# A change to a kernel

A Trainium2 kernel in raw Bass. Each change is traced through the code before it is run; then its result is given, and at the end why.

## The inputs

From the reference program:

~~~python
kernel_name = 'mk_gnn_preln_d4_gnn_r32_98f1df'
~~~

The reference program's inputs, by name, type and shape:

~~~text
x: float32 [50000, 64]
src: int32 [50000]
dst: int32 [50000]
edge_attr_64: float32 [50000, 64]
edge_weight: float32 [50000]
edge_weight1: float32 [50000, 1]
L0_gnn_W_f: float32 [192, 64]
L0_gnn_b_f: float32 [64]
L0_gnn_W_s: float32 [192, 64]
L0_gnn_b_s: float32 [64]
L1_gnn_W1: float32 [129, 64]
L1_gnn_b1: float32 [64]
L1_gnn_W2: float32 [64, 64]
L1_gnn_b2: float32 [64]
L2_gnn_W1l: float32 [64, 320]
L2_gnn_b1l: float32 [320]
L2_gnn_W1r: float32 [64, 320]
L2_gnn_b1r: float32 [320]
L2_gnn_att1: float32 [5, 64]
L2_gnn_bias1: float32 [64]
L2_gnn_W2l: float32 [64, 320]
L2_gnn_b2l: float32 [320]
L2_gnn_W2r: float32 [64, 320]
L2_gnn_b2r: float32 [320]
L2_gnn_att2: float32 [5, 64]
L2_gnn_bias2: float32 [64]
L2_gnn_Wfc: float32 [64, 64]
L2_gnn_bfc: float32 [64]
L3_gnn_W: float32 [64, 64]
L3_gnn_b: float32 [64]
L3_gnn_gamma: float32 [64]
L3_gnn_beta: float32 [64]
~~~

## The kernel

This version passes the check below. Parts that the changes do not touch are left out, as marked.

~~~python
from contextlib import ExitStack
import concourse.bass as bass
from concourse import mybir
F32 = mybir.dt.float32
BF16 = mybir.dt.bfloat16
I32 = mybir.dt.int32
ALU = mybir.AluOpType
ACT = mybir.ActivationFunctionType
AX = mybir.AxisListType
ds = bass.ds
P = 128
N = 50000
E = 50000
C = 64
H = 5
HC = H * C
TILES = 392
FULL = N // P
REST = N - FULL * P
BLK = 4
# ... lines 21 to 29 left out
GRP = 14
# ... lines 31 to 36 left out
SCAN_T = 25
SCAN_G = 16
SCAN_W = SCAN_G * P
SP_ROWS = SCAN_T * H
SLOPE = 0.2
# ... lines 42 to 47 left out
class Phase(ExitStack):
# ... lines 49 to 51 left out
    def sem(self, name):
        self.sems.append(self.nc.alloc_semaphore(name))
        return self.sems[-1]
# ... lines 55 to 59 left out
def wide(ap, axis, n):
    ap = ap.unsqueeze(axis)
    shape = list(ap.shape)
    shape[axis] = n
    return ap.broadcast_to(shape)
def loop(eng, n, body, peel=1):
    for j in range(peel):
        body(j, j == 0)
    with eng.Fori(peel, n) as i:
        body(i, False)
def need(eng, sem, count):
    if not (isinstance(count, int) and count <= 0):
        eng.wait_ge(sem, count)
class Chain:
    def __init__(self, eng, sem):
        self.eng, self.sem, self.n = eng, sem, 0
    def __call__(self, ins):
        self.n += 1
        ins.then_inc(self.sem, 1)
        self.eng.wait_ge(self.sem, self.n)
def build(nc, io, out):
    top = ExitStack()
    with top:
        def sb(name, shape, dt=F32, ctx=top):
            return ctx.enter_context(nc.sbuf_tensor(name, shape, dt))
        def dram(name, shape, dt=F32):
            return nc.dram_tensor(name, shape, dt, kind="Internal").ap()
        h_d = dram("h_d", (TILES * P, C))
# ... lines 88 to 90 left out
        x_d = dram("x_d", (TILES * P, C))
        al_d = dram("al_d", (4 * H, SCAN_T * SCAN_W))
        rest_d = dram("rest_d", (P, TILES + EXTRA, C))
        near_d = dram("near_d", (P, TILES + 1, C))
# ... lines 95 to 97 left out
        acc3 = acc[:, 0:(TILES + 1) * C].rearrange("p (b c) -> p b c", c=C)
        acc_h = acc[:, :].rearrange("p (b c) -> p b c", c=C + H)
        deg_in = sb("deg_in", [P, TILES + 1, 1])
        deg_out = sb("deg_out", [P, TILES])
# ... lines 102 to 115 left out
        eps = sb("eps", [P, 1])
# ... lines 117 to 161 left out
def setup(nc, io, S):
    acc, acc3, ident, ones, iota_n, iota_b = (S[k] for k in ("acc", "acc3", "ident", "ones", "iota_n", "iota_b"))
    dstf, rel, src_i, dst_i, gate = (S[k] for k in ("dstf", "rel", "src_i", "dst_i", "gate"))
    lo_i, extra_i, extra_n, extra_lo, eps, dst_d = (S[k] for k in ("lo_i", "extra_i", "extra_n", "extra_lo", "eps", "dst_d"))
    with Phase(nc) as ctx:
        def sb(name, shape, dt=F32):
            return ctx.enter_context(nc.sbuf_tensor(name, shape, dt))
        def sem(name):
            return ctx.sem((name))
# ... lines 171 to 184 left out
        square = sb("square", [P, TILES])
# ... lines 186 to 227 left out
        for g in range(2):
# ... lines 229 to 240 left out
            for s, side in enumerate("lr"):
                bias = w[f"L2_gnn_b{n}{side}"]
# ... lines 243 to 275 left out
        with nc.Block() as block:
            @block.sync
            def _(sp):
# ... lines 279 to 287 left out
                for b0 in range(0, FULL, 39):
                    sp.dma_start(acc3[:, b0:b0 + 39, :], io["x"][b0 * P:(b0 + 39) * P, :].rearrange("(b p) c -> p b c", p=P)).then_inc(s_x, 16)
                sp.dma_start(acc3[0:REST, FULL, :], io["x"][FULL * P:N, :]).then_inc(s_x, 16)
# ... lines 291 to 297 left out
                sp.dma_start(S["near_d"][:, TILES:TILES + 1, :], blank[:, :, 0:C]).then_inc(s_clean, 16)
# ... lines 299 to 305 left out
            def _(act):
                act.wait_ge(s_blank, 4)
                for dst, src in weights:
                    act.dma_start(dst, src).then_inc(s_weights, 16)
# ... lines 310 to 325 left out
            def _(dve):
# ... lines 327 to 330 left out
                nc.vector.memset(acc3[:, FULL:TILES + 1, :], 0.0).then_inc(s_blank, 1)
# ... lines 332 to 334 left out
                nc.vector.memset(eps[:, :], LN_EPS).then_inc(s_blank, 1)
# ... lines 336 to 371 left out
                chain(nc.vector.tensor_tensor(base[:, :], upto[:, :], more[:, :], ALU.subtract))
# ... lines 373 to 375 left out
                chain(nc.vector.tensor_tensor(hi[:, 0:TILES - 1], base[:, 1:TILES], base[:, 0:TILES - 1], ALU.subtract))
# ... lines 377 to 392 left out
                chain(nc.vector.scalar_tensor_tensor(out=upto[:, 0:EXTRA], in0=step[0:1, :], scalar=float(TILES), in1=a_of[0:1, :],
                                                     op0=ALU.add, op1=ALU.subtract))
# ... lines 395 to 406 left out
                for i in range(3):
                    chain(nc.vector.tensor_copy(cut_b[:, :], b0[:, :]))
                    chain(nc.vector.tensor_copy(cut[:, i, :], cut_b[:, :]))
                    chain(nc.vector.tensor_tensor(b0[:, :], b0[:, :], cut[:, i, :], ALU.subtract))
# ... lines 411 to 414 left out
                chain(nc.vector.tensor_copy(S["bias3"][:, :].rearrange("p (q c) -> p q c", q=2), wide(whole[:, :], 1, 2)))
                chain(nc.vector.tensor_reduce(bl_one[:, :], bl_col[:, :], AX.X, ALU.add))
                chain(nc.vector.scalar_tensor_tensor(out=S["gcol"][:, :], in0=bl_one[:, :], scalar=1.0 / H, in1=S["gcol"][:, :],
                                                     op0=ALU.mult, op1=ALU.add))
                for g in range(2):
                    chain(nc.vector.tensor_reduce(bl_sum[g][:, :], bl_row[g][:, :].rearrange("p (h c) -> p c h", h=H), AX.X, ALU.add))
                    chain(nc.vector.scalar_tensor_tensor(out=S["gbias"][g][:, :], in0=bl_sum[g][:, :], scalar=1.0 / H, in1=S["gbias"][g][:, :],
                                                         op0=ALU.mult, op1=ALU.add))
                for g in range(2):
# ... lines 424 to 431 left out
                    for to, of in ((0, 0), (2, 8), (4, 2), (6, 4), (8, 6)):
                        chain(nc.vector.tensor_reduce(S["acat"][g][:, NQ, to:to + 2], heads[:, of:of + 2, :], AX.X, ALU.add))
                    chain(nc.vector.tensor_tensor(att_h[g][:, 1, :], att_h[g][:, 1, :], att_h[g][:, 2, :], ALU.add))
                    chain(nc.vector.tensor_tensor(att_h[g][:, 1, :], att_h[g][:, 1, :], att_h[g][:, 0, :], ALU.mult))
                    chain(nc.vector.tensor_reduce(S["lin_b"][g][:, :], att_h[g][:, 1:2, :], AX.X, ALU.add))
# ... lines 437 to 440 left out
            def _(pe):
# ... lines 442 to 458 left out
                for n, left in enumerate((None, wide_diff)):
                    for c in range(4):
                        mm = nc.tensor.matmul(counted[:, n, :], ones[0:CT, :] if left is None else left[:, c, :], passed[:, c, :],
                                              start=(c == 0), stop=(c == 3))
                mm.then_inc(s_ends, 1)
                pe.wait_ge(s_rel, 1)
                for c in range(4):
# ... lines 466 to 492 stand in the diff
                if layer == 3:
# ... lines 494 to 578 stand in the diff
    with eng.Fori(0, (NB - LEAD) // UN) as i:
        for u in range(LEAD, LEAD + UN):
            body(i * UN + u, u, i)
def has(n, least):
    return not (isinstance(n, int) and n < least)
class NodeSums:
    def __init__(self, nc, S, ctx, name, width, more=None):
        self.nc, self.S, self.width, self.more = nc, S, width, more
        self.sums_to = S["acc_h"] if width == C + H else S["acc3"]
        self.hots = [ctx.enter_context(nc.sbuf_tensor(f"hot_{name}_{k}", [P, BLK, WIN * P], F32)) for k in range(2)]
        self.parts = [ctx.enter_context(nc.psum_tensor(f"part_{name}_{k}", [P, 2, WIN, MOVED], F32)) for k in range(2)]
        self.apart, self.hot_ready, self.summed, self.added = (ctx.sem(f"{n}_{name}") for n in ("apart", "hot_ready", "summed", "added"))
    def hot(self, act, n, k):
        need(act, self.summed, BLK * (n - 1))
        for t in range(BLK):
            ins = self.nc.scalar.activation(self.hots[k][:, t, :], self.S["iota_n"][:, :], ACT.Abs, scale=-1.0,
                                            bias=self.S["rel"][:, ds(n * BLK + t, 1)])
        ins.then_inc(self.apart, 1)
        act.wait_ge(self.apart, n + 1)
        self.nc.scalar.activation(self.hots[k][:, :, :], self.hots[k][:, :, :], ACT.Relu, scale=-1.0, bias=1.0).then_inc(self.hot_ready, 1)
# ... lines 599 to 611 left out
    def add(self, dve, n, los):
        for t in range(BLK):
# ... lines 614 to 618 left out
            ins = self.nc.vector.tensor_tensor(x, x, part[:, t % 2, :, 0:x.shape[2]], ALU.add)
            if self.more is not None:
                y = self.more[:, ds(los[t], WIN), :]
                ins = self.nc.vector.tensor_tensor(y, y, part[:, t % 2, :, C:self.width], ALU.add)
            ins.then_inc(self.added, 1)
class NearRows:
    def __init__(self, nc, S, ctx, name, table, z, z_used):
        self.nc, self.S, self.z, self.z_used = nc, S, z, z_used
        self.table = table
        def sb(n, shape, count, dt=F32):
            return [ctx.enter_context(nc.sbuf_tensor(f"{n}_{name}_{k}", shape, dt)) for k in range(count)]
# ... lines 630 to 642 left out
    def tiles(self, eng, i, row, most):
        return self.nc.values_load_multi_w_load_instructions(self.S["extra_i"][0:1, row, ds(i * RING - RING, RING)], engines=(eng.engine,),
                                                             min_val=0, max_val=most)[1]
    def fetch_rest(self, pool):
        def body(i):
            for k in range(RING):
                pool.wait_ge(self.left_ready[k], 2 * i)
                pool.wait_ge(self.rest_out[k], 16 * i)
                self.nc.gpsimd.tensor_tensor(self.spare[k][:, :], self.S["iota_p"][:, 0:1], self.S["iota_p"][:, 0:1], ALU.add).then_inc(self.asked[k], 1)
                self.nc.gpsimd.indirect_dma_start(out=self.rest[k], out_offset=None, in_=self.table[:, :],
                                                  in_offset=bass.IndirectOffsetOnAxis(ap=self.left[k][:, 0:1], axis=0)).then_inc(self.rest_in[k], 16)
        self.turns(pool, body)
    def mask_rest(self, dve):
        def body(i):
            a = self.tiles(dve, i, 0, TILES - 1)
# ... lines 658 to 669 left out
    def store_rest(self, sp):
        for k in range(RING):
            sp.sem_inc(self.rest_out[k], 16)
        def body(i):
            a = self.tiles(sp, i, 2, TILES + EXTRA - 1)
            for k in range(RING):
                sp.wait_ge(self.masked[k], i)
                sp.dma_start(self.S["rest_d"][:, ds(a[k], 1), :].rearrange("p a c -> p (a c)"), self.rest[k]).then_inc(self.rest_out[k], 16)
            for k in range(RING):
                sp.wait_ge(self.rest_out[k], 16 * i + 16)
# ... lines 680 to 689 left out
    def load(self, sp, n, u):
# ... lines 691 to 696 left out
        for t in range(BLK):
            sp.dma_start(self.near[k][:, t, :, :], self.S["near_d"][:, ds(los[t], WIN), :]).then_inc(self.near_in[k], 16)
# ... lines 699 to 701 left out
    def hot(self, dve, n, u, i):
        self.arrived(dve, u, i)
        need(dve, self.z_used, n - 1)
        for w in range(WIN):
            ins = self.nc.vector.tensor_scalar(self.hotT[u % 2][:, w, :], self.relb[u % RINGS][:, :], self.S["iota_p"][:, w:w + 1], None, ALU.is_equal)
        ins.then_inc(self.hotT_ready, 1)
# ... lines 708 to 732 left out
def gated_edges(nc, io, S):
    h_d, m_d, ident = S["h_d"], S["m_d"], S["ident"]
    m_rows = m_d.rearrange("(g b p) c -> g p b c", p=P, b=BLK)
    LAST_E = E - (NB - 1) * BLK * P
    with Phase(nc) as ctx:
        name = "e0"
        def sem(n):
            return ctx.sem(f"{n}_{name}")
        def ring(n, shape, count=RINGS):
            return [ctx.enter_context(nc.sbuf_tensor(f"{n}_{name}_{k}", shape, F32)) for k in range(count)]
        def ps(n, shape, count=2):
# ... lines 744 to 756 left out
        with nc.Block() as block:
            @block.gpsimd
            def _(pool):
                near.fetch_rest(pool)
                near.gather(pool, gathered)
# ... lines 762 to 826 left out
                def body(n, u, i):
                    turn(n, u, i)
                    if has(n, 2):
                        scatter(n - 2, u + UN - 2)
                    project(n, u)
# ... lines 832 to 835 left out
            def _(act):
# ... lines 837 to 843 left out
                def gates(n, u):
# ... lines 845 to 848 left out
                    nc.scalar.activation(by_half(ef[k]), pre[k][:, :, 0:2, 0:C], ACT.Exp, scale=-1.0).then_inc(f_step, 1)
                    act.wait_ge(s_step, 2 * n + 1)
                    nc.scalar.activation(ab[k][:, :, :], ab[k][:, :, :], ACT.Exp, scale=-1.0).then_inc(s_step, 1)
                    act.wait_ge(f_step, 2 * n + 1)
                    nc.scalar.activation(ef[k][:, :, :], ef[k][:, :, :], ACT.Ln, bias=1.0).then_inc(f_step, 1)
                    act.wait_ge(s_step, 2 * n + 2)
                    nc.scalar.activation(ln[k][:, :, :], ab[k][:, :, :], ACT.Ln, bias=1.0).then_inc(sg_ready, 1)
                    act.wait_ge(f_step, 2 * n + 2)
                    for t in range(BLK):
                        nc.scalar.activation(sg[k][:, t, :], ef[k][:, t, :], ACT.Exp, scale=-1.0,
                                             bias=S["gate"][:, ds(n * BLK + t, 1)]).then_inc(sg_ready, 1)
                def body(n, u, i):
                    copies(n, u)
                    if has(n, 1):
                        gates(n - 1, u + 1)
                        sums.hot(act, n - 1, (u + 1) % 2)
# ... lines 865 to 887 left out
                def body(n, u, i):
                    near.hot(dve, n, u, i)
                    if has(n, 4):
                        sums.add(dve, n - 4, sums.windows(dve, n - 4))
                    if has(n, 2):
                        message(n - 2, u)
                        finish_message(n - 2, u + UN - 2, i + (u - 2) // RINGS)
# ... lines 895 to 903 left out
def plain_edges(nc, io, S):
    h_d, m_d, ident = S["h_d"], S["m_d"], S["ident"]
# ... lines 906 to 908 left out
    with Phase(nc) as ctx:
        name = "e1"
        def sem(n):
            return ctx.sem(f"{n}_{name}")
        def ring(n, shape, count=RINGS, dt=F32):
            return [ctx.enter_context(nc.sbuf_tensor(f"{n}_{name}_{k}", shape, dt)) for k in range(count)]
        def one(n, shape, dt=F32):
            return ring(n, shape, 1, dt)[0]
        def ps(n, shape, count=2):
# ... lines 918 to 930 left out
        with nc.Block() as block:
            @block.gpsimd
            def _(pool):
                near.fetch_rest(pool)
                near.gather(pool, gathered)
# ... lines 936 to 1002 left out
                def body(n, u, i):
                    turn(n, u, i)
                    if has(n, 1):
                        second(n - 1, u + 1)
                        degrees(n - 1, u + 1)
                    if has(n, 2):
                        scatter(n - 2, u + UN - 2)
                    first_layer(n, u, i)
# ... lines 1011 to 1019 left out
            def _(act):
                def body(n, u, i):
# ... lines 1022 to 1029 left out
                    nc.scalar.activation(uT[k][:, :], uTp[k][:, :], ACT.Relu, bias=S["b1"][:, 0:1]).then_inc(uT_ready, 1)
# ... lines 1031 to 1033 left out
            def _(dve):
# ... lines 1035 to 1051 left out
                def digits(n, u):
                    need(dve, counted, n - 1)
                    for t in range(BLK):
                        at = ds(n * BLK + t, 1)
                        nc.vector.tensor_scalar(hot_lo[u % 2][:, t, :], S["iota_n"][:, 0:P], lof[:, at], None, ALU.is_equal)
                        ins = nc.vector.tensor_scalar(hot_hi[u % 2][:, t, :], S["iota_b"][:, :], hif[:, at], None, ALU.is_equal)
                    ins.then_inc(lo_hi, 1)
                def message(n, u, r):
                    dve.wait_ge(mp_ready, n + 1)
                    need(dve, m_out[u % RINGS], 16 * r)
                    nc.vector.tensor_tensor(m[u % RINGS][:, :, 0:C], mp[:, :, :], wide(S["b1b"][:, :], 1, BLK), ALU.add).then_inc(m_ready, 1)
                def body(n, u, i):
                    near.hot(dve, n, u, i)
                    digits(n, u)
                    if has(n, 1):
                        message(n - 1, u + UN - 1, i + (u - 1) // RINGS)
                    if has(n, 3):
                        sums.add(dve, n - 3, sums.windows(dve, n - 3))
# ... lines 1070 to 1076 left out
                nc.vector.tensor_copy(S["deg_out"][:, :], count[:, :])
# ... lines 1078 to 1098 left out
            def _(sp):
                def body(n, u, i):
                    k = u % RINGS
                    sp.wait_ge(gathered[k], 16 * BLK * (i + u // RINGS + 1))
                    sp.dma_start(m_rows[ds(n, 1)].rearrange("g p b c -> (g p) b c")[:, :, 0:C], z[k][:, :, 0:C]).then_inc(stored[k], 16)
                blocks(sp, body)
                for k in range(RINGS):
                    sp.wait_ge(stored[k], 16 * len(range(k, NB, RINGS)))
            @block.tensor
            def _(pe):
                pe.wait_ge(s_clear, 1)
                def body(n, u, i):
                    pe.wait_ge(gathered[u % RINGS], 16 * BLK * (i + u // RINGS + 1))
                    sums.multiply(pe, n, u % 2, z[u % RINGS])
                blocks(pe, body)
            @block.vector
            def _(dve):
                for k in range(RINGS):
                    nc.vector.memset(z[k][:, :, C:MOVED], 0.0)
                nc.vector.memset(S["acc"][:, :], 0.0).then_inc(s_clear, 1)
                dve.wait_ge(s_clear, 1)
                def body(n, u, i):
                    sums.add(dve, n, sums.windows(dve, n))
                blocks(dve, body)
            @block.scalar
            def _(act):
                def body(n, u, i):
                    sums.hot(act, n, u % 2)
                blocks(act, body)
def extra_pass(nc, S, which):
# ... lines 1129 to 1132 left out
    with Phase(nc) as ctx:
        name = f"r{which}"
        m = [ctx.enter_context(nc.sbuf_tensor(f"m_{name}_{k}", [P, width], F32)) for k in range(RING)]
        at = [ctx.enter_context(nc.sbuf_tensor(f"at_{name}_{k}", [P, 1], F32)) for k in range(RING)]
        hot = [ctx.enter_context(nc.sbuf_tensor(f"hot_{name}_{k}", [P, WIN * P], F32)) for k in range(RING)]
        part = [ctx.enter_context(nc.psum_tensor(f"part_{name}_{k}", [P, WIN, width], F32)) for k in range(RING)]
# ... lines 1139 to 1148 left out
        with nc.Block() as block:
            @block.sync
            def _(sp):
                for k in range(RING):
                    sp.sem_inc(summed[k], 1)
                def body(i):
                    a = load(sp, 0, i)
                    for k in range(RING):
                        sp.wait_ge(summed[k], i)
                        sp.dma_start(m[k][:, :], m_rows[ds(a[k], 1), :, 0:width].rearrange("a p c -> (a p) c")).then_inc(m_in[k], 16)
                all_turns(sp, body)
            @block.tensor
            def _(pe):
                def body(i):
                    for k in range(RING):
                        pe.wait_ge(hot_ready[k], i)
                        pe.wait_ge(m_in[k], 16 * i)
                        pe.wait_ge(added[k], i)
                        for w in range(WIN):
                            mm = nc.tensor.matmul(part[k][:, w, :], hot[k][:, w * P:(w + 1) * P], m[k][:, :], start=True, stop=True)
                        mm.then_inc(summed[k], 1)
                all_turns(pe, body)
            @block.vector
            def _(dve):
                for k in range(RING):
                    dve.sem_inc(added[k], 1)
                def body(i):
                    a, b = load(dve, 0, i), load(dve, 1, i)
                    for k in range(RING):
                        nc.vector.tensor_tensor(at[k][:, :], S["dstf"][:, ds(a[k], 1)], S["extra_lo"][:, ds(i * RING - RING + k, 1)],
                                                ALU.subtract).then_inc(at_ready[k], 1)
# ... lines 1180 to 1182 left out
                    for k in range(RING):
# ... lines 1184 to 1187 left out
                        ins = nc.vector.tensor_tensor(x, x, part[k][:, :, 0:x.shape[2]], ALU.add)
                        if more is not None:
                            y = more[:, ds(b[k], WIN), :]
                            ins = nc.vector.tensor_tensor(y, y, part[k][:, :, C:width], ALU.add)
                        ins.then_inc(added[k], 1)
                    dve.wait_ge(added[RING - 1], i + 1)
                all_turns(dve, body)
def attention_logits(nc, S, g):
    table = S["h_d"] if g == 0 else S["g_d"]
    ident, wcat, bcat, acat, lin_b = (S["ident"], *(S[n][g] for n in ("wcat", "bcat", "acat", "lin_b")))
    with Phase(nc) as ctx:
# ... lines 1199 to 1201 left out
        def sb(n, shape, count=2):
            return [ctx.enter_context(nc.sbuf_tensor(f"{n}_{name}_{k}", shape, F32)) for k in range(count)]
# ... lines 1204 to 1216 left out
        with nc.Block() as block:
            @block.gpsimd
            def _(pool):
                near.fetch_rest(pool)
                near.gather(pool, gathered)
# ... lines 1222 to 1277 left out
                def body(n, u, i):
                    turn(n, u, i)
                    if has(n, 1):
                        contract(n - 1, (u + 1) % 2)
                    project(n, u % 2)
# ... lines 1283 to 1286 left out
            def _(act):
                def body(n, u, i):
                    need(act, alp_ready, n - 1)
                    for q in range(3):
                        act.wait_ge(t_ready, NQ * n + q + 1)
                        nc.scalar.activation(leak[u % 2][:, q, :], tp[q][:, :], ACT.Relu, bias=bcat[:, 0, q:q + 1],
                                             scale=1.0 - SLOPE).then_inc(leak_ready, 1)
                    for side in range(2):
                        act.wait_ge(t_ready, NQ * n + 4 + side)
                        for q in range(2):
                            nc.scalar.activation(by_side(leak[u % 2][:, 3 + q, :])[:, side], tp[3 + side][:, q * 2 * P:(q + 1) * 2 * P].rearrange("p (r e) -> p r e", e=P),
                                                 ACT.Relu, bias=bcat[:, 0, 3 + q:4 + q], scale=1.0 - SLOPE).then_inc(leak_ready, 1)
# ... lines 1299 to 1313 left out
                def body(n, u, i):
                    near.hot(dve, n, u, i)
                    if has(n, 1):
                        take_rows(n - 1, u - 1, i)
# ... lines 1318 to 1321 left out
def softmax_stats(nc, S, g):
    acc, al, als, ident, ones, dst_d = S["acc"], S["al"], S["als"], S["ident"], S["ones"], S["dst_d"]
    R, W, T, G = SP_ROWS, SCAN_W, SCAN_T, SCAN_G
# ... lines 1325 to 1329 left out
        def sb(n, shape):
            return ctx.enter_context(nc.sbuf_tensor(f"{n}_{name}", shape, F32))
# ... lines 1332 to 1344 left out
            def _(sp):
                for off, dst in ((1, dst_own), (0, dst_prev), (2, dst_next)):
                    for h in range(H):
                        sp.dma_start(dst[h * T:(h + 1) * T, :], dst_d[off:off + T * W].rearrange("(t e) -> t e", e=W)).then_inc(s_in, 16)
                for part, (e, x) in enumerate(((lg, ls), (mx, pen_f))):
                    for to, h, at in ((e, 0, 0), (e, 2, 4), (e, 4, 6), (x, 0, 8), (x, 2, 2), (x, 4, 7)):
                        count = 1 if h == 4 else 2
                        sp.dma_start(to[h * T:(h + count) * T, :],
                                     S["al_d"][part * 2 * H + at:part * 2 * H + at + count, :].rearrange("h (t e) -> (h t) e", e=W)).then_inc(s_in, 16)
# ... lines 1354 to 1375 left out
            def _(act):
                act.wait_ge(s_e, 1)
                nc.scalar.activation(lg, lg, ACT.Exp).then_inc(s_a, 1)
                nc.scalar.activation(ls, ls, ACT.Exp).then_inc(s_a, 1)
# ... lines 1380 to 1443 left out
def attention_messages(nc, S, g):
# ... lines 1445 to 1448 left out
    with Phase(nc) as ctx:
        name = f"m{g}"
        def sem(n):
            return ctx.sem(f"{n}_{name}")
        def ring(n, shape, count=RINGS):
            return [ctx.enter_context(nc.sbuf_tensor(f"{n}_{name}_{k}", shape, F32)) for k in range(count)]
# ... lines 1455 to 1463 left out
        with nc.Block() as block:
# ... lines 1465 to 1473 left out
                def body(n, u, i):
                    load(n, u)
                    if has(n, RINGS - 1):
                        store(n - RINGS + 1, u + UN - RINGS + 1)
# ... lines 1478 to 1483 left out
            def _(pe):
                def project(n, u):
                    for q in range(2):
                        need(pe, weighted, 2 * n if q else 2 * n - 3)
                        for half in range(2):
                            rows = slice(half * C, (half + 1) * C)
# ... lines 1490 to 1497 left out
                def body(n, u, i):
                    pe.wait_ge(hs_in[u % RINGS], 16 * (i + u // RINGS + 1))
                    project(n, u)
                    if has(n, 2):
                        scatter(n - 2, u + UN - 2)
# ... lines 1503 to 1506 left out
            def _(act):
                def body(n, u, i):
                    sums.hot(act, n, u % 2)
                    need(act, sums.summed, BLK * (n - RINGS + 1))
                    need(act, m_out[u % RINGS], 16 * (i + u // RINGS))
                    nc.scalar.copy(m[u % RINGS][:, :, C:C + H], als[:, ds(n * BLK, BLK), :]).then_inc(als_in, 1)
                blocks(act, body)
            @block.vector
            def _(dve):
                nc.vector.memset(S["acc"][:, 0:HALF], 0.0).then_inc(s_clear, 1)
                dve.wait_ge(s_clear, 2)
                def weigh(n, u):
# ... lines 1519 to 1521 left out
                    for q in range(2):
                        dve.wait_ge(xl_ready, 2 * n + q + 1)
                        nc.vector.tensor_tensor(heads[:, 2 * q:2 * q + 2], xl[slot(u, q)][:, :, 0:HC].rearrange("p t (h c) -> p t h c", h=H),
                                                wide(al[:, ds(n * BLK + 2 * q, 2), :], 3, C), ALU.mult).then_inc(weighted, 1)
                def body(n, u, i):
                    weigh(n, u)
                    if has(n, 2):
                        sums.add(dve, n - 2, sums.windows(dve, n - 2))
# ... lines 1530 to 1544 left out
                    pool.wait_ge(step, 2 * n + 2)
                    need(pool, m_out[u % RINGS], 16 * r)
                    need(pool, sums.summed, BLK * (n - RINGS + 1))
                    nc.gpsimd.tensor_tensor(m[u % RINGS][:, :, 0:C], half_sum[k][:, :, 0, :], prod[k][:, :, 4 * C:5 * C], ALU.add).then_inc(m_ready, 1)
                def body(n, u, i):
                    add_heads(n, u, i + u // RINGS)
                blocks(pool, body)
def attention_nodes(nc, S, g):
# ... lines 1553 to 1559 stand in the diff
        name = f"a{g}"
        def sems(n):
            return [ctx.sem((f"{n}_{name}_{k}")) for k in range(RINGS)]
        def sem(n):
            return ctx.sem(f"{n}_{name}")
        def sb(n, shape, count=2):
            return [ctx.enter_context(nc.sbuf_tensor(f"{n}_{name}_{k}", shape, F32)) for k in range(count)]
        hn, xo, gout = (sb(n, [P, BLK, C], RINGS) for n in ("hn", "xo", "gout"))
# ... lines 1568 to 1573 left out
        hn_in, xo_in, g_out = sems("hn_in"), sems("xo_in"), sems("g_out")
# ... lines 1575 to 1579 left out
        wself = ctx.enter_context(nc.sbuf_tensor(f"wself_{name}", [P, TILES, H], F32))
        alone = ctx.enter_context(nc.sbuf_tensor(f"alone_{name}", [P, TILES], F32))
        def slot(u, q):
            return 2 if q else u % 2
        with nc.Block() as block:
            @block.sync
            def _(sp):
                def store(n, u):
                    sp.wait_ge(g_ready, n + 1)
                    sp.dma_start(g_rows[ds(n, 1)].rearrange("g p b c -> (g p) b c"), gout[u % RINGS][:, :, :]).then_inc(g_out[u % RINGS], 16)
                    sp.dma_start(S["near_d"][:, ds(n * BLK, BLK), :], gout[u % RINGS][:, :, :]).then_inc(g_out[u % RINGS], 16)
                def body(n, u, i):
                    k = u % RINGS
                    need(sp, hTp_ready, n - RINGS + 1)
# ... lines 1594 to 1600 stand in the diff
                if g == 0:
                    for n in range(NB - RINGS + 1, NB):
                        store(n, n)
                    for k in range(RINGS):
                        sp.wait_ge(g_out[k], 32 * len(range(k, NB, RINGS)))
            @block.tensor
            def _(pe):
                def turn(n, u, i):
# ... lines 1609 to 1615 left out
                def project(n, u):
                    pe.wait_ge(hT_ready, n + 1)
                    for q in range(2):
                        need(pe, weighted, 2 * n if q else 2 * n - 3)
                        for half in range(2):
                            rows = slice(half * C, (half + 1) * C)
# ... lines 1622 to 1636 left out
                def body(n, u, i):
                    turn(n, u, i)
                    if g == 1 and has(n, 3):
                        turn_back(n - 3, (u + 1) % 2)
                    if has(n, 1):
                        project(n - 1, u + 1)
                    if g == 1 and has(n, 3):
                        last_layer(n - 3, (u + 1) % 2)
# ... lines 1645 to 1654 left out
            def _(act):
# ... lines 1656 to 1661 left out
                def finish_g(n, u, r):
                    act.wait_ge(total_ready, n + 1)
                    need(act, g_out[u % RINGS], 32 * r)
                    nc.scalar.activation(gout[u % RINGS][:, :, :], total[u % 2][:, :, :], ACT.Relu).then_inc(g_ready, 1)
                def take_g(n, k):
                    act.wait_ge(gTp_ready, n + 1)
                    need(act, fcp_ready, n - 1)
                    nc.scalar.activation(gT[k][:, :], gTp[:, :], ACT.Relu, bias=S["gcol"][:, 0:1]).then_inc(gT_ready, 1)
                def body(n, u, i):
                    take_h(n, u % 2)
                    if g == 1 and has(n, 3):
                        take_g(n - 3, (u + 1) % 2)
                    if g == 0 and has(n, 2):
                        finish_g(n - 2, u + UN - 2, i + (u - 2) // RINGS)
# ... lines 1676 to 1682 left out
            def _(pool):
                def add_rest(n, k):
                    tiles = ds(n * BLK, BLK)
                    need(pool, total_ready, n - 1)
                    if g == 0:
                        nc.gpsimd.tensor_tensor(rest[k][:, :, :], acc_h[:, tiles, 0:C], wide(S["gbias"][0][:, :], 1, BLK), ALU.add).then_inc(based, 1)
                        pool.wait_ge(based, n + 1)
                    pool.wait_ge(weighted, 2 * n + 2)
                    here = rest[k][:, :, :] if g == 0 else acc_h[:, tiles, 0:C]
# ... lines 1692 to 1699 left out
                def body(n, u, i):
                    if g == 1:
                        k = u % RINGS
                        pool.wait_ge(xo_in[k], 16 * (i + u // RINGS + 1))
                        nc.gpsimd.tensor_tensor(xo[k][:, :, :], xo[k][:, :, :], wide(S["bfc"][:, :], 1, BLK), ALU.add).then_inc(xb_ready, 1)
                    add_rest(n, u % 2)
                    add_halves(n, u % 2)
                    if g == 1:
                        add_total(n, u % 2)
                blocks(pool, body)
            @block.vector
            def _(dve):
                nc.vector.tensor_scalar(alone[:, :], deg_in[:, 0:TILES, 0], 0.0, 1.0 / H, ALU.is_equal, ALU.mult).then_inc(s_self, 1)
                dve.wait_ge(s_self, 1)
                nc.vector.tensor_tensor(wself[:, :, :], acc_h[:, 0:TILES, C:C + H], wide(alone[:, :], 2, H), ALU.add).then_inc(s_self, 1)
                dve.wait_ge(s_self, 2)
                def weigh(n, u):
# ... lines 1717 to 1719 left out
                    for q in range(2):
                        dve.wait_ge(xl_ready, 2 * n + q + 1)
                        nc.vector.tensor_tensor(prod[k][:, 2 * q:2 * q + 2, :].rearrange("p t (h c) -> p t h c", h=H),
                                                xl[slot(u, q)][:, :, 0:HC].rearrange("p t (h c) -> p t h c", h=H),
                                                wide(wself[:, ds(n * BLK + 2 * q, 2), :], 3, C), ALU.mult).then_inc(weighted, 1)
# ... lines 1725 to 1732 left out
                def new_x(n, u):
                    dve.wait_ge(fcp_ready, n + 1)
                    dve.wait_ge(xb_ready, n + 1)
                    nc.vector.tensor_tensor(acc3[:, ds(n * BLK, BLK), :], fcp[:, :, :], xo[u % RINGS][:, :, :], ALU.add).then_inc(x_done, 1)
                def body(n, u, i):
                    weigh(n, u)
                    if g == 0 and has(n, 1):
                        add_total(n - 1, (u + 1) % 2)
                    if g == 1 and has(n, 2):
                        new_x(n - 2, u + UN - 2)
# ... lines 1743 to 1748 left out
def finish(nc, S, out):
    acc, acc3, deg_in, ident, x_d = S["acc"], S["acc3"], S["deg_in"], S["ident"], S["x_d"]
    wide3, bn = S["w3"], S["bn"]
    NB, W = PAIRS, 2 * BLK * C
    HALF = W
    LAST = N - (NB - 1) * 2 * W - W
    XG, XS, OR = 7, 3, 4
    x_rows = x_d.rearrange("(g h p i) c -> g p h (i c)", h=2 * XG, p=P, i=BLK)
    with Phase(nc) as ctx:
# ... lines 1758 to 1760 left out
        def sem(n):
            return ctx.sem((f"{n}_{name}"))
        def sb(n, shape, count=2):
            return [ctx.enter_context(nc.sbuf_tensor(f"{n}_{name}_{k}", shape, F32)) for k in range(count)]
# ... lines 1765 to 1769 left out
        total, mean, neg_mean, std, scale, shift, neg_scale, neg_shift = (col[:, i:i + 1] for i in range(8))
        fs, aT = sb("fs", [P, BLK, 2, C]), sb("aT", [P, W])
        y = sb("y", [P, W])
        sq, e, neg = y, aT, [f[:, :, :, :].rearrange("p t h c -> p (t h c)") for f in fs]
# ... lines 1774 to 1788 left out
        with nc.Block() as block:
            @block.sync
            def _(sp):
                for g in range(XS):
                    sp.dma_start(xin[g][:, :, :], x_rows[g]).then_inc(x_in[g], 16)
                for n in range(NB):
# ... lines 1795 to 1803 left out
                    if n % XG == XG - 1 and g < NB // XG:
                        sp.dma_start(xin[g % XS][:, :, :], x_rows[g]).then_inc(x_in[g % XS], 16)
# ... lines 1806 to 1808 left out
            def _(dve):
# ... lines 1810 to 1817 left out
                nc.vector.reciprocal(din[:, :], din[:, :]).then_inc(s_d, 1)
                dve.wait_ge(s_d, 3)
                for n in range(NB + 1):
                    k = n % 2
                    if n < NB:
                        if n >= 2:
                            dve.wait_ge(turned, n - 1)
                        tiles = slice(n * 2 * BLK, (n + 1) * 2 * BLK)
                        nc.vector.tensor_tensor(fs[k][:, :, :, :].rearrange("p t h c -> p h t c"),
                                                acc3[:, tiles, :].rearrange("p (h t) c -> p h t c", h=2),
                                                wide(din[:, tiles].rearrange("p (h t) -> p h t", h=2), 3, C), ALU.mult).then_inc(scaled, 1)
# ... lines 1829 to 1860 left out
                for n in range(NB):
# ... lines 1862 to 1864 left out
                    nc.vector.tensor_scalar(y[k][:, :], acc[:, n * W:(n + 1) * W], scale, shift, ALU.mult, ALU.add).then_inc(y_done, 1)
# ... lines 1866 to 1873 left out
            def _(act):
                act.wait_ge(s_d, 1)
                nc.scalar.activation(din[:, :], din[:, :], ACT.Sqrt).then_inc(s_d, 1)
# ... lines 1877 to 1889 left out
                nc.scalar.activation(std, tot[:, 1:2], ACT.Sqrt, bias=S["eps"][:, 0:1], scale=1.0 / N).then_inc(s_a, 1)
                act.wait_ge(s_sum, 4)
                for n in range(NB):
# ... lines 1893 to 1895 left out
                    nc.scalar.activation(neg[k][:, :], acc[:, n * W:(n + 1) * W], ACT.Relu, bias=neg_shift, scale=neg_scale).then_inc(neg_done, 1)
# ... lines 1897 to 1899 left out
                    nc.scalar.activation(e[k][:, :], neg[k][:, :], ACT.Exp, scale=-1.0).then_inc(e_done, 1)
# ... lines 1901 to 1948 left out
~~~

## The check

Each version is built for the chip and then run in the instruction-level simulator with its race detector on. The run must end, and the outputs must be finite and agree with the reference within bounds. A version can fail by a data race, a semaphore race, a deadlock, NaN or inf, wrong values, a read of memory that it has not written, or a refusal by the build. The simulator fills memory that was never written with NaN and refuses most reads of bytes that still belong to an earlier tile.

## Change 1, to the kernel above

~~~diff
--- before.py
+++ after.py
@@ -466,27 +466,31 @@
                     tr = nc.tensor.transpose(rel_rows[:, c, :], rel[:, c * CT:(c + 1) * CT], ident[:, :])
                 tr.then_inc(s_ends, 1)
 def node_pass(nc, S, layer):
-    acc3, h_d, x_d, eps, deg_out = S["acc3"], S["h_d"], S["x_d"], S["eps"], S["deg_out"]
-    groups = TILES // GRP
+    acc3, h_d, x_d, near_d, eps, deg_out = (S[k] for k in ("acc3", "h_d", "x_d", "near_d", "eps", "deg_out"))
+    G, DEEP = TILES // GRP, 4
+    TWO = 2 if layer == 3 else DEEP
     with Phase(nc) as ctx:
         def sem(name):
             return ctx.sem((f"{name}{layer}"))
-        def sb(name, shape):
-            return [ctx.enter_context(nc.sbuf_tensor(f"{name}{layer}_{k}", shape, F32)) for k in range(2)]
+        def sb(name, shape, deep=DEEP):
+            return [ctx.enter_context(nc.sbuf_tensor(f"{name}{layer}_{k}", shape, F32)) for k in range(deep)]
         mean, var, rstd = sb("mean", [P, GRP]), sb("var", [P, GRP]), sb("rstd", [P, GRP])
-        xc, sq, h, xs = (sb(n, [P, GRP, C]) for n in ("xc", "sq", "h", "xs"))
-        dsc = ctx.enter_context(nc.sbuf_tensor(f"dsc{layer}", [P, TILES], F32))
-        n_mean, n_cent, n_sq, n_var, n_std, n_norm, n_h, n_add, n_dg = (
-            [sem(f"{n}_{k}_") for k in range(2)]
-            for n in ("n_mean", "n_cent", "n_sq", "n_var", "n_std", "n_norm", "n_h", "n_add", "n_dg"))
-        n_out = [sem(f"n_out_{k}_") for k in range(2)]
-        n_rec = sem("n_rec")
+        xc, sq, h = (sb(n, [P, GRP, C]) for n in ("xc", "sq", "h"))
+        if layer == 3:
+            xs, hd = sb("xs", [P, GRP, C], TWO), sb("hd", [P, GRP, C], TWO)
+            dsc = ctx.enter_context(nc.sbuf_tensor(f"dsc{layer}", [P, TILES], F32))
+        n_sum, n_mean, n_cent, n_sq, n_var, n_std, n_inv, n_h, n_add, n_dg, n_rec = (
+            sem(n) for n in ("n_sum", "n_mean", "n_cent", "n_sq", "n_var", "n_std", "n_inv", "n_h", "n_add", "n_dg", "n_rec"))
+        n_out = [sem(f"n_out_{k}_") for k in range(TWO)]
+        outs = 32
+        n_xout = sem("n_xout")
         h_rows = h_d.rearrange("(g b p) c -> g p b c", p=P, b=GRP)
-        near_d = S["near_d"]
-        outs = 16 * (1, 1, 2, 2)[layer] + (16 if layer < 3 else 0)
         x_rows = x_d.rearrange("(g b p) c -> g p b c", p=P, b=GRP)
+        x_parts = x_d.rearrange("(p b) c -> p b c", p=P)
         def bc(v):
-            return wide(v, 2, C)
+            return wide(v[:, :], 2, C)
+        def tiles(g):
+            return slice(g * GRP, (g + 1) * GRP)
         with nc.Block() as block:
             @block.vector
             def _(dve):
@@ -494,85 +498,103 @@
                     nc.vector.tensor_scalar(dsc[:, :], deg_out[:, :], 1.0, None, ALU.max).then_inc(n_rec, 1)
                     dve.wait_ge(n_rec, 2)
                     nc.vector.reciprocal(dsc[:, :], dsc[:, :]).then_inc(n_rec, 1)
-                    dve.wait_ge(n_rec, 3)
-                def body(j, first):
-                    for k in range(2):
-                        x = acc3[:, ds((2 * j + k) * GRP, GRP), :]
-                        nc.vector.tensor_reduce(mean[k][:, :], x, AX.X, ALU.add).then_inc(n_mean[k], 1)
-                    for k in range(2):
-                        x = acc3[:, ds((2 * j + k) * GRP, GRP), :]
-                        dve.wait_ge(n_mean[k], j * 2 + 1)
-                        nc.vector.tensor_scalar(mean[k][:, :], mean[k][:, :], 1.0 / C, None, ALU.mult).then_inc(n_mean[k], 1)
-                        dve.wait_ge(n_mean[k], j * 2 + 2)
-                        if not first:
-                            dve.wait_ge(n_h[k], j)
-                        nc.vector.tensor_tensor(xc[k][:, :, :], x, bc(mean[k][:, :]), ALU.subtract).then_inc(n_cent[k], 1)
-                    for k in range(2):
-                        dve.wait_ge(n_sq[k], j + 1)
-                        nc.vector.tensor_reduce(var[k][:, :], sq[k][:, :, :], AX.X, ALU.add).then_inc(n_var[k], 1)
-                    for k in range(2):
-                        dve.wait_ge(n_std[k], j + 1)
-                        nc.vector.reciprocal(rstd[k][:, :], rstd[k][:, :]).then_inc(n_norm[k], 1)
-                        dve.wait_ge(n_norm[k], j * 2 + 1)
-                        nc.vector.tensor_tensor(xc[k][:, :, :], xc[k][:, :, :], bc(rstd[k][:, :]), ALU.mult).then_inc(n_norm[k], 1)
-                    for k in range(2):
-                        x = acc3[:, ds((2 * j + k) * GRP, GRP), :]
-                        if layer == 0:
-                            dve.wait_ge(n_h[k], j + 1)
-                            nc.vector.tensor_tensor(x, x, h[k][:, :, :], ALU.add).then_inc(n_add[k], 1)
-                        if layer == 3:
-                            dve.wait_ge(n_h[k], j + 1)
-                            if not first:
-                                dve.wait_ge(n_out[k], 32 * j)
-                            nc.vector.tensor_tensor(xs[k][:, :, :], x, h[k][:, :, :], ALU.add).then_inc(n_add[k], 1)
-                            nc.vector.tensor_tensor(sq[k][:, :, :], h[k][:, :, :], bc(dsc[:, ds((2 * j + k) * GRP, GRP)]),
-                                                    ALU.mult).then_inc(n_dg[k], 1)
-                loop(dve, groups // 2, body)
+                def add_up(g):
+                    need(dve, n_cent, g - DEEP + 1)
+                    nc.vector.tensor_reduce(mean[g % DEEP][:, :], acc3[:, tiles(g), :], AX.X, ALU.add).then_inc(n_sum, 1)
+                def take_mean(g):
+                    dve.wait_ge(n_sum, g + 1)
+                    nc.vector.tensor_scalar(mean[g % DEEP][:, :], mean[g % DEEP][:, :], 1.0 / C, None, ALU.mult).then_inc(n_mean, 1)
+                def spread(g):
+                    dve.wait_ge(n_sq, g + 1)
+                    need(dve, n_std, g - DEEP + 1)
+                    nc.vector.tensor_reduce(var[g % DEEP][:, :], sq[g % DEEP][:, :, :], AX.X, ALU.add).then_inc(n_var, 1)
+                def normalise(g):
+                    k = g % DEEP
+                    dve.wait_ge(n_std, g + 1)
+                    nc.vector.reciprocal(rstd[k][:, :], rstd[k][:, :]).then_inc(n_inv, 1)
+                    if layer != 3:
+                        need(dve, n_out[k], outs * (g // DEEP))
+                    if layer in (0, 3):
+                        need(dve, n_add, g - DEEP + 1)
+                    if layer == 3:
+                        need(dve, n_dg, g - DEEP + 1)
+                    dve.wait_ge(n_inv, g + 1)
+                    nc.vector.scalar_tensor_tensor(out=h[k][:, :, :], in0=xc[k][:, :, :], scalar=0.0, in1=bc(rstd[k]),
+                                                   op0=ALU.max, op1=ALU.mult).then_inc(n_h, 1)
+                for g in range(G + 3):
+                    if g < G:
+                        add_up(g)
+                    if 2 <= g < G + 2:
+                        spread(g - 2)
+                    if g < G:
+                        take_mean(g)
+                    if g >= 3:
+                        normalise(g - 3)
+            @block.gpsimd
+            def _(pool):
+                def centre(g):
+                    pool.wait_ge(n_mean, g + 1)
+                    need(pool, n_h, g - DEEP + 1)
+                    nc.gpsimd.tensor_tensor(xc[g % DEEP][:, :, :], acc3[:, tiles(g), :], bc(mean[g % DEEP]), ALU.subtract).then_inc(n_cent, 1)
+                def add_h(g):
+                    k = g % DEEP
+                    pool.wait_ge(n_h, g + 1)
+                    x = acc3[:, tiles(g), :]
+                    if layer == 3:
+                        need(pool, n_out[g % TWO], outs * (g // TWO))
+                    nc.gpsimd.tensor_tensor(x if layer == 0 else xs[g % TWO][:, :, :], x, h[k][:, :, :], ALU.add).then_inc(n_add, 1)
+                for g in range(G + 4):
+                    if g < G:
+                        centre(g)
+                    if layer in (0, 3) and g >= 4:
+                        add_h(g - 4)
             @block.scalar
             def _(act):
                 if layer == 3:
                     act.wait_ge(n_rec, 1)
                     nc.scalar.activation(dsc[:, :], dsc[:, :], ACT.Sqrt).then_inc(n_rec, 1)
-                def body(j, first):
-                    for k in range(2):
-                        act.wait_ge(n_cent[k], j + 1)
-                        if layer == 3 and not first:
-                            act.wait_ge(n_out[k], 32 * j)
-                        nc.scalar.activation(sq[k][:, :, :], xc[k][:, :, :], ACT.Square).then_inc(n_sq[k], 1)
-                    for k in range(2):
-                        act.wait_ge(n_var[k], j + 1)
-                        if not first:
-                            act.wait_ge(n_norm[k], 2 * j)
-                        nc.scalar.activation(rstd[k][:, :], var[k][:, :], ACT.Sqrt, bias=eps[:, 0:1], scale=1.0 / C).then_inc(n_std[k], 1)
-                    for k in range(2):
-                        act.wait_ge(n_norm[k], 2 * j + 2)
-                        if not first:
-                            act.wait_ge(n_out[k], outs * j)
-                            if layer in (0, 3):
-                                act.wait_ge(n_add[k], j)
-                            if layer == 3:
-                                act.wait_ge(n_dg[k], j)
-                        nc.scalar.activation(h[k][:, :, :], xc[k][:, :, :], ACT.Relu).then_inc(n_h[k], 1)
-                loop(act, groups // 2, body)
+                def square(g):
+                    act.wait_ge(n_cent, g + 1)
+                    need(act, n_var, g - DEEP + 1)
+                    nc.scalar.activation(sq[g % DEEP][:, :, :], xc[g % DEEP][:, :, :], ACT.Square).then_inc(n_sq, 1)
+                def root(g):
+                    act.wait_ge(n_var, g + 1)
+                    need(act, n_h, g - DEEP + 1)
+                    nc.scalar.activation(rstd[g % DEEP][:, :], var[g % DEEP][:, :], ACT.Sqrt, bias=eps[:, 0:1], scale=1.0 / C).then_inc(n_std, 1)
+                def by_degree(g):
+                    k = g % DEEP
+                    act.wait_ge(n_h, g + 1)
+                    act.wait_ge(n_rec, 3)
+                    need(act, n_out[g % TWO], outs * (g // TWO))
+                    for b in range(GRP):
+                        ins = nc.scalar.activation(hd[g % TWO][:, b, :], h[k][:, b, :], ACT.Copy, scale=dsc[:, g * GRP + b:g * GRP + b + 1])
+                    ins.then_inc(n_dg, 1)
+                for g in range(G + 4):
+                    if g < G:
+                        square(g)
+                    if 1 <= g < G + 1:
+                        root(g - 1)
+                    if layer == 3 and g >= 4:
+                        by_degree(g - 4)
             @block.sync
             def _(sp):
-                def body(j, first):
-                    for k in range(2):
-                        g = 2 * j + k
-                        if layer == 3:
-                            sp.wait_ge(n_add[k], j + 1)
-                            sp.dma_start(x_rows[ds(g, 1)].rearrange("g p b c -> (g p) b c"), xs[k][:, :, :]).then_inc(n_out[k], 16)
-                            sp.wait_ge(n_dg[k], j + 1)
-                            sp.dma_start(h_rows[ds(g, 1)].rearrange("g p b c -> (g p) b c"), sq[k][:, :, :]).then_inc(n_out[k], 16)
-                        else:
-                            sp.wait_ge(n_h[k], j + 1)
-                            sp.dma_start(h_rows[ds(g, 1)].rearrange("g p b c -> (g p) b c"), h[k][:, :, :]).then_inc(n_out[k], 16)
-                            sp.dma_start(near_d[:, ds(g * GRP, GRP), :], h[k][:, :, :]).then_inc(n_out[k], 16)
-                            if layer == 2:
-                                sp.dma_start(x_rows[ds(g, 1)].rearrange("g p b c -> (g p) b c"), acc3[:, ds(g * GRP, GRP), :]).then_inc(n_out[k], 16)
-                loop(sp, groups // 2, body)
-                for k in range(2):
-                    sp.wait_ge(n_out[k], outs * (groups // 2))
+                for g in range(G):
+                    k, two = g % DEEP, g % TWO
+                    if layer == 3:
+                        sp.wait_ge(n_add, g + 1)
+                        sp.dma_start(x_rows[g], xs[two][:, :, :]).then_inc(n_out[two], 16)
+                        sp.wait_ge(n_dg, g + 1)
+                        sp.dma_start(h_rows[g], hd[two][:, :, :]).then_inc(n_out[two], 16)
+                    else:
+                        if layer == 2:
+                            sp.dma_start(x_parts[:, tiles(g), :], acc3[:, tiles(g), :]).then_inc(n_xout, 16)
+                        sp.wait_ge(n_h, g + 1)
+                        sp.dma_start(h_rows[g], h[k][:, :, :]).then_inc(n_out[two], 16)
+                        sp.dma_start(near_d[:, tiles(g), :], h[k][:, :, :]).then_inc(n_out[two], 16)
+                for k in range(TWO):
+                    sp.wait_ge(n_out[k], outs * len(range(k, G, TWO)))
+                if layer == 2:
+                    sp.wait_ge(n_xout, 16 * G)
 def blocks(eng, body):
     for n in range(LEAD):
         body(n, n, 0)
@@ -1553,7 +1575,7 @@
     acc3, acc_h, deg_in, ident = S["acc3"], S["acc_h"], S["deg_in"], S["ident"]
     table = S["h_d"] if g == 0 else S["g_d"]
     rows_in = table.rearrange("(g b p) c -> g p b c", p=P, b=BLK)
-    x_rows = S["x_d"].rearrange("(g b p) c -> g p b c", p=P, b=BLK)
+    x_parts = S["x_d"].rearrange("(p b) c -> p b c", p=P)
     g_rows = S["g_d"].rearrange("(g b p) c -> g p b c", p=P, b=BLK)
     wl, wfc = S["wl"][g], S["wfc"]
     with Phase(nc) as ctx:
@@ -1594,7 +1616,7 @@
                     sp.dma_start(hn[k][:, :, :], rows_in[ds(n, 1)].rearrange("g p b c -> (g p) b c")).then_inc(hn_in[k], 16)
                     if g == 1:
                         need(sp, x_done, n - RINGS + 1)
-                        sp.dma_start(xo[k][:, :, :], x_rows[ds(n, 1)].rearrange("g p b c -> (g p) b c")).then_inc(xo_in[k], 16)
+                        sp.dma_start(xo[k][:, :, :], x_parts[:, ds(n * BLK, BLK), :]).then_inc(xo_in[k], 16)
                     elif has(n, RINGS - 1):
                         store(n - RINGS + 1, u + UN - RINGS + 1)
                 blocks(sp, body)
~~~

### Trace

1. Inventory, in diff order.
   - Names: `near_d` comes from `S`. `G = 28`, `DEEP = 4`, and `TWO` is 2 in layer 3, otherwise 4.
   - Buffers: `mean`, `var`, `rstd`, `xc`, `sq` and `h` are four deep. `xs`, `hd` and `dsc` exist only in layer 3.
   - Semaphores: eleven single ones, `n_out[TWO]`, and `n_xout`.
   - Views: `x_parts` is new and `bc` takes a tile.
   - DVE: `add_up`, `take_mean`, `spread`, `normalise`.
   - Pool: `centre`, `add_h`. ACT: `square`, `root`, `by_degree`.
   - SP: stores with static indices; the layer 2 x store now goes through `x_parts`.
   - `attention_nodes`: `x_rows` becomes `x_parts`, and the `xo` load uses it.

2. Names and views. `dsc` is created under `layer == 3` and touched only there. `h_rows[g]` and `x_rows[g]` drop the first axis and leave [128, 14, 64]. `bc(rstd[k])` gives [128, 14, 64]. `x_d` has 392*128 rows, so "(p b) c" with p=128 gives b=392. `tiles(27)` is 378..391, in range for `x_parts`, and `acc3` has 393 tiles.

3. Does the new row order of x reach a reader that expects the old one? Layer 2 writes partition p, tile b to row p*392+b. `attention_nodes` with g=1 reads `x_parts[:, ds(n*BLK, BLK), :]`, n up to 97, tiles 388..391, with the same mapping. `finish` reads `x_d` in natural node order, and layer 3 still writes `x_rows[g]`, row b*128+p. The two users agree with their writers; the suspicion closes.

4. Arithmetic. Before: relu((x-mean)*rstd). Now: max(xc,0)*rstd. The root of var/C+eps is positive, so both are equal. For padding rows rstd is finite through `eps`. Layer 3 h used to be multiplied by `bc(dsc[...])` into `sq`; now `hd` takes `scale=dsc[:, g*GRP+b:...+1]` per tile b, a [P,1] operand, which the Trainium skill's ScalarE page accepts as a per-partition scale. The column matches tile g*14+b.

5. New operands. Pool works only on `acc3`, `mean`, `xc`, `h` and `xs`, all SBUF fp32, with no PSUM. Subtract and add are ordinary tensor_tensor operations. The DVE instruction has an immediate 0.0 and two SBUF tensors, both starting at partition 0.

6. Slot reuse of `mean`. `add_up(4)` overwrites `mean[0]` after `need(dve, n_cent, 1)`, so `centre(0)` is complete. `take_mean(4)` waits `n_sum` 5, closing the DVE read after write. At g=27 the wait is `n_cent` 24, which is `centre(23)`, the previous holder of slot 3.

7. `xc`. `centre(4)` waits `n_h` 1. `normalise(0)` followed `n_std` 1, which followed `n_var` 1, which followed `n_sq` 1, so both readers of `xc[0]` are finished. `normalise(g)` reads pool's write: ACT waited `n_cent` before `square(g)`, and DVE waited `n_sq`. Ordered.

8. `sq`, `var`, `rstd`. `square(4)` waits `n_var` 1: the reader of `sq[0]` is done. `spread(4)` waits `n_std` 1: `root(0)` has read `var[0]`. `root(4)` waits `n_h` 1: the multiply by `rstd[0]` is done. The reciprocal in place waits `n_std` g+1, and its consumer waits `n_inv` g+1.

9. `h`. Layers 0 to 2: `normalise(4)` waits `n_out[0]` >= 32, both stores of group 0. At g=27: `n_out[3]` >= 192 = 32*6, groups 3,7,...,23, which are six. Layer 0 adds `n_add` >= g-3, and layer 3 has `n_add` and `n_dg` >= g-3. Each reader is covered.

10. Could the in-place layer 0 add hit `acc3` before its readers finish? `add_h(g)` waits `n_h` g+1, which lies behind `n_std`, `n_sq`, `n_cent` and `n_mean` of g. Both `add_up(g)` and `centre(g)` are complete. Groups are disjoint columns. The Pool-to-Pool read is of the same partitions and behind a semaphore chain, so the warning about Q7 cores does not apply.

11. `xs` and `hd`, two deep. `add_h(2)` and `by_degree(2)` wait `n_out[0]` >= 32. That needs both stores of group 0 in full. Can a partial count of a later store satisfy it? The x store of group 2 needs `n_add` 3, after Pool already saw 32, so the count was reached by group 0 alone; ACT's later look sees at least the same complete 32. At g=27 the wait is 32*13 on `n_out[1]`, groups 1..25, thirteen of them. The final wait is 32*14 for each slot. In other layers it is 32*7.

12. `by_degree` issues 14 activations and only the last increments. The Trainium skill's PSUM page calls the ScalarE queue strict FIFO, so the last completion covers the 14 disjoint writes. `dsc` is covered by `act.wait_ge(n_rec, 3)`. The `n_rec` order is DVE 1, ACT 2 after its wait, DVE 3 after its wait: a single chain.

13. `n_xout` has 28 stores in flight and is read only at 448, the complete sum, so a mixed count cannot mislead. Layer 2 writes no `acc3`, and the block does not end for SP until that wait passes, so the later memset of `acc` follows it.

14. Deadlock, first trips. DVE g=0: `add_up(0)`, `take_mean(0)`. g=1 is alike. g=2: `add_up(2)`, then `spread(0)` wants `n_sq` 1; `centre(0)` needs only `n_mean` 1, and `square(0)` needs `n_cent` 1. g=3: `spread(1)` wants `square(1)`; ACT gets there after `root(0)`, which needs `n_var` 1 from DVE trip 2. Then `normalise(0)` wants `root(0)`. It moves.

15. Middle trip g=10, layer 3. `add_up(10)` wants `centre(6)`, which wants h(2) from trip 5. `spread(8)` wants `square(8)`; before it ACT did `by_degree(3)` (h(3), trip 6) and Pool before `centre(8)` did `add_h(3)`. `normalise(7)` wants `root(7)`, behind `square(8)`, and `n_add` 4, `n_dg` 4, i.e. `add_h(3)` and `by_degree(3)` in trip 7, which need h(3). The stores they wait for are group 1, with `n_add` and `n_dg` 2 available. No edge points forward.

16. Last trips. DVE ends at g=30 with `normalise(27)`; `spread(27)` is g=29. ACT `root(27)` is g=28, `by_degree(27)` and Pool's `add_h(27)` are g=31. SP's `n_h`, `n_add` and `n_dg` reach 28. Counts match.

17. Space. Groups are 3584 bytes: 12 of them plus 4 in layer 3 make 57344, against 28672 before. The total cannot be formed, since most persistent buffers are left out; `acc` alone is about 108 KB of 208 KiB, so the fit is likely but not proven.

18. Weighing. No fault was found in ordering, counts, layout or progress. The riskiest new access is Pool's in-place add on `acc3` in layer 0, closed by `pool.wait_ge(n_h, g + 1)`. The remaining doubt is the unseen SBUF total. The forecast is a pass.

Verdict before the run: it passes the check (chance of passing: 84 in 100).

### Result

The version passed the check. It also gave the right result on a Trainium2 chip.

## Why change 1 passed

A near version failed with a semaphore race:

~~~text
SemaphoreRace: DVE (I-11980) waits for semaphore $111 n_out_0_2 >= 48, which can be met by SP (I-12489) (incremented it to 16), SP (I-12491) (incremented it to 32), SP (I-12492) (incremented it to 48) and also by SP (I-12491) (incremented it to 32), SP (I-12492) (incremented it to 48), SP (I-12505) (incremented it to 64): on hardware the wait may pass after either.
~~~

From that version to this one:

~~~diff
--- before.py
+++ after.py
@@ -483,5 +483,6 @@
             sem(n) for n in ("n_sum", "n_mean", "n_cent", "n_sq", "n_var", "n_std", "n_inv", "n_h", "n_add", "n_dg", "n_rec"))
         n_out = [sem(f"n_out_{k}_") for k in range(TWO)]
-        outs = 48 if layer == 2 else 32
+        outs = 32
+        n_xout = sem("n_xout")
         h_rows = h_d.rearrange("(g b p) c -> g p b c", p=P, b=GRP)
         x_rows = x_d.rearrange("(g b p) c -> g p b c", p=P, b=GRP)
@@ -587,5 +588,5 @@
                     else:
                         if layer == 2:
-                            sp.dma_start(x_parts[:, tiles(g), :], acc3[:, tiles(g), :]).then_inc(n_out[two], 16)
+                            sp.dma_start(x_parts[:, tiles(g), :], acc3[:, tiles(g), :]).then_inc(n_xout, 16)
                         sp.wait_ge(n_h, g + 1)
                         sp.dma_start(h_rows[g], h[k][:, :, :]).then_inc(n_out[two], 16)
@@ -593,4 +594,6 @@
                 for k in range(TWO):
                     sp.wait_ge(n_out[k], outs * len(range(k, G, TWO)))
+                if layer == 2:
+                    sp.wait_ge(n_xout, 16 * G)
 def blocks(eng, body):
     for n in range(LEAD):
~~~

The easiest place to break was the reuse of `h[k]` in layer 2. `normalise(4)` overwrites `h[0]` after `need(dve, n_out[k], outs * (g // DEEP))`, so 32 must mean both group 0 reads of `h[0]` have landed. The `h_rows` and `near_d` stores of group 4 cannot add early: both stand behind `sp.wait_ge(n_h, g + 1)`, and `n_h` 5 comes from `normalise(4)` itself.

The layer 2 x store stands before that wait, reads only `acc3`, and can run ahead. It therefore increments `n_xout`, read only at `16 * G` = 448, the full total.

In the near version it incremented `n_out[two]` and `outs` was 48. The message shows `n_out_0_2 >= 48` met by I-12489, I-12491 and I-12492, or by the last two and I-12505. Likely I-12489 is group 0's x store, I-12491 and I-12492 its other two, and I-12505 group 4's x store. The second set reaches 48 without I-12489.

The rule is stated by the message, and the Trainium skill's DMA page agrees: with two DMAs in flight on one semaphore, a later one's increments can fill an earlier one's count. The chip run was correct for this version; no chip run of the near version is shown.

The trace in hindsight. The forecast was right. Steps 9 and 13 decide it, but only in part: step 9 counts 32 and 192 correctly without asking whether group 4's stores can add early in layers 0 to 2. `sp.wait_ge(n_h, g + 1)` closes that. Step 13 closes `n_xout` at 448. Step 11 makes the mixed-count test properly, but for layer 3 only.

Step 14 is false: "ACT gets there after `root(0)`". ACT trip 1 runs `square(1)` and then `root(0)`, so `square(1)` comes first. Progress still holds.

Step 17's 57344 and 28672 bytes recount correctly; its fit rested on left-out buffers, and the result settles it.

To carry over. When DMA stores of several groups share a slot semaphore, check that each later group's store is ordered after the slot's wait, or after the increments which that wait counts; a store ordered after neither can be given its own semaphore, read at the full total.
